# A change to a kernel

A Trainium2 kernel in raw Bass. Each change is traced through the code before it is run; then its result is given, and at the end why.

## The inputs

From the reference program:

~~~python
kernel_name = 'mk_seq_preln_d1_jaxref_r8_177d91'
~~~

The reference program's inputs, by name, type and shape:

~~~text
L0_attn_x: float32 [4, 1024, 128]
L0_attn_W_x: float32 [128, 96]
L0_attn_W_dt: float32 [64, 128]
L0_attn_b_dt: float32 [128]
L0_attn_A_log: float32 [128, 16]
L0_attn_D: float32 [128]
L0_attn_W_out: float32 [128, 128]
L0_attn_b_out: float32 [128]
L0_ffn_routing_W: float32 [8, 128]
L0_ffn_expert_bias: float32 [8]
L0_ffn_sW1: float32 [128, 64]
L0_ffn_sb1: float32 [64]
L0_ffn_sW2: float32 [64, 128]
L0_ffn_sb2: float32 [128]
L0_ffn_rW1: float32 [8, 128, 64]
L0_ffn_rb1: float32 [8, 64]
L0_ffn_rW2: float32 [8, 64, 128]
L0_ffn_rb2: float32 [8, 128]
~~~

## The kernel

This version passes the check below. Parts that the changes do not touch are left out, as marked.

~~~python
from contextlib import ExitStack
import concourse.bass as bass
from concourse import mybir
ALU = mybir.AluOpType
ACT = mybir.ActivationFunctionType
AX = mybir.AxisListType
F32 = mybir.dt.float32
I32 = mybir.dt.int32
BF16 = mybir.dt.bfloat16
P = 128
FREE = 1
LN_EPS = 1e-5
LOG_TINY = 27.631021115928547
UNDERFLOW = -104.0
# ... lines 15 to 24 stand in the diff
    B, L, DM = x.shape
    R = W_dt.shape[0]
    N = A_log.shape[1]
    E, _, H = rW1.shape
    T = L // P
    TT = TAIL // P
    TH = T // 2
    HT = TH * P
    TB = B * TT
    J = T // TT
    U = 2 * J
    UA = U - 2
    NB = E * H // P
    NK = NB + 1
    EB = P // H
    GR = 3 * E + 1
    KX = H + GR
    SEG = TAIL + 1
    assert DM == P and H == 64 and N == 16 and L % HT == 0 and B == 4
    offs, total = [], 0
    for _, ns, w, _ in CLASSES:
# ... lines 46 to 52 stand in the diff
            return ctx.enter_context(nc.sbuf_tensor(name, shape, dt))
        def sem(name):
            return ctx.enter_context(nc.semaphore(name))
        bank = ctx.enter_context(nc.psum_tensor("bank", [P, 8, 512], F32))
# ... lines 57 to 68 left out
        cwout = sb("cwout", [P, P])
        alog = sb("alog", [P, N])
        aneg = sb("aneg", [P, N])
        aval = sb("aval", [P, N])
        dcol = sb("dcol", [P, 1])
        bdt = sb("bdt", [P, 1])
        bout = sb("bout", [P, P])
# ... lines 76 to 84 left out
        xa = sb("xa", [P, J, B, TT, P])
        ra = sb("ra", [P, J, B, TT, P])
        tst = sb("tst", [P, TB, 6])
        tmv = sb("tmv", [P, TB, 2])
        trs = sb("trs", [P, TB])
        txn = sb("txn", [P, TB, P])
        txT = sb("txT", [P, TB, P])
# ... lines 92 to 94 left out
        tdl = sb("tdl", [P, B, SEG])
        tsu = sb("tsu", [P, B, SEG])
        tw = sb("tw", [P, B, TAIL])
        tbc = sb("tbc", [P, TB, 2 * N])
        gprod = sb("gprod", [P, N, B])
        gmax = sb("gmax", [P, 1])
        gmx1 = sb("gmx1", [1, 1])
# ... lines 102 to 107 stand in the diff
        rs1 = sb("rs1", [P, UA, TH])
        xT1 = sb("xT1", [P, 2, TH, P])
        st2 = sb("st2", [P, 2, TH, 6])
        mv2 = sb("mv2", [P, 2, TH, 2])
        rs2 = sb("rs2", [P, 2, TH])
        xn2 = sb("xn2", [P, 2, TH, P])
# ... lines 114 to 148 left out
        gmv = sb("gmv", [P, T, 2])
        grs = sb("grs", [P, T])
# ... lines 151 to 154 left out
        def sems(names):
            return [sem(n) for n in names.split()]
        ld_wx, ld_wout, ld_small, ld_bout, ld_ffn1, ld_ffn2, ld_rw = \
            sems("ld_wx ld_wout ld_small ld_bout ld_ffn1 ld_ffn2 ld_rw")
        ld_x = [sem(f"ld_x{j}") for j in range(J)]
        stored = sems("stored0 stored1")
        zeroed, consts, consts2, picked, wxT_t, wxT_c, wcomb_p, wcomb_c, rwT_p, rwT_c, dwout_c, avg_p, cwout_c = \
            sems("zeroed consts consts2 picked wxT_t wxT_c wcomb_p wcomb_c rwT_p rwT_c dwout_c avg_p cwout_c")
# ... lines 163 to 170 stand in the diff
        g_zero, g_su, g_w, g_col, g_BC, g_a, g_s, g_v, g_h, g_hs, g_zc, g_y, g_o, g_res, g_yT = \
            sems("g_zero g_su g_w g_col g_BC g_a g_s g_v g_h g_hs g_zc g_y g_o g_res g_yT")
        s_st, s_mv, s_ve, s_rs, s_o, s_x1 = sems("s_st s_mv s_ve s_rs s_o s_x1")
        n_st, n_mv, n_ve, n_rs, n_xn = sems("n_st n_mv n_ve n_rs n_xn")
        turned, turn_read = sems("turned turn_read")
        r_p, r_lg, r_ab, r_ex, r_ln, r_pos, r_u, r_u1, r_rc, r_l1, r_q, r_tq, r_spq, r_sp, r_lnsp, r_act = \
            sems("r_p r_lg r_ab r_ex r_ln r_pos r_u r_u1 r_rc r_l1 r_q r_tq r_spq r_sp r_lnsp r_act")
# ... lines 178 to 180 left out
        f_up, f_silu, f_gT, f_cf, f_g, f_dn, f_out = sems("f_up f_silu f_gT f_cf f_g f_dn f_out")
# ... lines 182 to 185 left out
        GENERAL = 1
# ... lines 187 to 190 left out
        def past(eng, semaphore, count):
            if not (isinstance(count, int) and count <= 0):
                eng.wait_ge(semaphore, count)
# ... lines 194 to 196 left out
        def unit(t, u):
            h = B // 2 * (u % 2)
            return t[:, u // 2, h:h + B // 2, :, :].rearrange("p b s d -> p (b s) d")
# ... lines 200 to 211 stand in the diff
            _, ns, w, _ = CLASSES[c]
            return t[:, offs[c]:offs[c] + ns * B * w]
        def wide(t, c):
            _, ns, w, _ = CLASSES[c]
            return flat(t, c).rearrange("p (n b w) -> p n b w", n=ns, b=B)
        def chunk(t, c, i):
            v = flat(t, c)
            return v[:, ROWS * i:min(ROWS * (i + 1), v.shape[1])]
        yT = wide(fv, 0)[:, 0]
        banks = bank[:, :, :].rearrange("p k n -> p (k n)")
        def psum_class(c):
            _, ns, w, first = CLASSES[c]
# ... lines 224 to 227 left out
        def _(sp):
# ... lines 229 to 261 left out
        def _(pool):
# ... lines 263 to 269 left out
            pool.memset(logt[:, :], LOG_TINY).then_inc(consts, 1)
            pool.memset(mask[:, :], 1.0).then_inc(zeroed, 1)
            pool.memset(tdl[:, :, TAIL:SEG], 0.0).then_inc(consts, 1)
            pool.wait_ge(zeroed, 2)
            pool.memset(mask[:, TAIL::SEG], 0.0).then_inc(consts, 1)
            def inv_sqrt(rs, mv, n, mv_ready, sum_ready, ready, u):
                pool.wait_ge(mv_ready, u + 1)
# ... lines 277 to 327 stand in the diff
            for e in range(E):
                pool.memset(ramp[:, e:e + 1], float(E - e)).then_inc(consts2, 1)
            pool.wait_ge(zeroed, 4)
            pool.affine_select(out=identb[:, :], in_=identb[:, :], compare_op=ALU.not_equal, fill=1.0,
                               base=0, pattern=[[-1, P]], channel_multiplier=1).then_inc(consts2, 1)
            for i in range(3):
                if i:
                    pool.wait_ge(picked, i)
# ... lines 336 to 345 stand in the diff
                pool.tensor_scalar(lgr[:, :, :], lg[:, :, :], 0.0, None, ALU.max).then_inc(r_pos, 1)
                pool.wait_ge(r_ex, v)
                pool.tensor_scalar(lgu[:, :, :], lge[:, :, :], 1.0, -1.0, ALU.add, ALU.add).then_inc(r_u, 1)
                pool.wait_ge(r_u, v)
                pool.tensor_scalar(lgu[:, :, :], lgu[:, :, :], TINY, None, ALU.max).then_inc(r_u1, 1)
                pool.wait_ge(r_ln, v)
                pool.tensor_scalar(lgq[:, :, :], lga[:, :, :], TINY, None, ALU.add).then_inc(r_l1, 1)
                pool.wait_ge(r_rc, v)
                pool.wait_ge(r_l1, v)
                pool.tensor_tensor(lgq[:, :, :], lgq[:, :, :], lgu[:, :, :], ALU.mult).then_inc(r_q, 1)
                pool.wait_ge(r_q, v)
                pool.tensor_tensor(lgq[:, :, :], lgq[:, :, :], lge[:, :, :], ALU.mult).then_inc(r_tq, 1)
                pool.wait_ge(r_tq, v)
                pool.wait_ge(r_pos, v)
                pool.tensor_tensor(lgq[:, :, :], lgq[:, :, :], lgr[:, :, :], ALU.add).then_inc(r_spq, 1)
                pool.wait_ge(r_spq, v)
                pool.tensor_scalar(lsp[:, :, :], lgq[:, :, :], LEAST, None, ALU.max).then_inc(r_sp, 1)
            sums = [0]
            def add(dst, a, b):
                pool.tensor_tensor(dst, a, b, ALU.add).then_inc(t_sum, 1)
                sums[0] += 1
# ... lines 367 to 402 stand in the diff
            pool.sem_inc(t_yall, 1)
            norm2(6)
            norm2(7)
            softplus(3)
        @block.scalar
        def _(act):
# ... lines 409 to 426 left out
            def evac1(u):
                past(act, s_o, u - 1)
                turn_out("first", u, xT1[:, u % 2, :, :].rearrange("p t q -> p (t q)"))
# ... lines 430 to 457 left out
            logarithm(0)
            logarithm(1)
# ... lines 460 to 465 stand in the diff
                    act.wait_ge(multiplied, 1 + sum(q[1] >= MANY for q in CLASSES[:c]))
                    op = act.activation(flat(dst, c), flat(dst, c), func, **bias)
                else:
                    for n in range(ns):
                        op = act.activation(wide(dst, c)[:, n], src, func,
                                            scale=aval[:, k0 + n:k0 + n + 1], **bias)
                op.then_inc(ready, 1)
            act.wait_ge(t_dl, 2)
# ... lines 474 to 482 stand in the diff
                    act.wait_ge(g_tp, b + 1)
                    act.copy(gxT[:, :, :].rearrange("p t q -> p (t q)"), two(0)).then_inc(g_xT, 1)
# ... lines 485 to 494 left out
                    with act.Fori(0, N) as n:
                        i = N * b + n
                        act.wait_ge(g_col, 3 * i + 3)
                        act.wait_ge(g_h, i + FREE)
                        act.activation(gd[:, :], gdl[:, 0:L], ACT.Exp, scale=gan[:, :]).then_inc(g_a, 1)
                        act.wait_ge(g_hs, i + FREE)
# ... lines 501 to 517 stand in the diff
                act.wait_ge(r_lg, v)
                act.activation(lga[:, :, :], lg[:, :, :], ACT.Abs).then_inc(r_ab, 1)
# ... lines 520 to 523 left out
            def roots(j):
                v = j + 1
                act.wait_ge(r_sp, v)
                act.activation(lga[:, :, :], lsp[:, :, :], ACT.Ln).then_inc(r_lnsp, 1)
                act.wait_ge(r_lnsp, v)
                act.activation(gact[:, :, :], lga[:, :, :], ACT.Exp, scale=0.5).then_inc(r_act, 1)
                act.preload_act_table_set("silu_and_others")
# ... lines 531 to 536 left out
            def silu(u, k):
                act.wait_ge(f_up, NK * u + k + 1)
                src = bank[:, 2 + (NK * u + k) % 2, :]
                if k < NB:
                    past(act, f_g, NB * (u - 1) + k + 1)
                    act.activation(hs[:, k, :], src, ACT.Silu, bias=b1[:, k:k + 1]).then_inc(f_silu, 1)
                else:
                    past(act, f_dn, u - 1)
# ... lines 545 to 568 stand in the diff
        def _(pe):
            pe.wait_ge(consts, 2)
            pe.wait_ge(ld_wx, 32)
            pe.transpose(bank[0:R, 7, 0:P], wx[:, 0:R], ident[:, :]).then_inc(wxT_t, 1)
            pe.wait_ge(wxT_c, 1)
            pe.matmul(bank[:, 2, 0:P], wxT[:, :], wdt[:, :], start=True, stop=True).then_inc(wcomb_p, 1)
            pe.wait_ge(dwout_c, 1)
            pe.matmul(bank[:, 4, 0:P], average[:, :], dwout[:, :], start=True, stop=True).then_inc(avg_p, 1)
            def turn(kind, u, tile, ready, count):
                pe.wait_ge(ready, count)
                past(pe, turn_read, turn_no(kind, u) - 1)
                for t in range(TH):
                    mm = pe.transpose(bank[:, 0, P * t:P * t + P], tile(t), ident[:, :])
                mm.then_inc(turned, 1)
            def turn1(u):
                turn("first", u, lambda t: unit(xa, u)[:, t, :], ld_x[u // 2], 16 * B)
            def turn2(u):
                turn("second", u, lambda t: xn2[:, u % 2, t, :], n_xn, u + 1)
            def turn_gates(u):
                pe.wait_ge(r_cf, u // 2 + 1)
                pe.wait_ge(turn_read, turn_no("gates", u) - 1)
                for t in range(TH):
                    mm = pe.matmul(bank[0:GR, 0, P * t:P * t + P], g3[:, u // 2 % 2, TH * (u % 2) + t, :],
                                   identb[:, :], start=True, stop=True)
                mm.then_inc(turned, 1)
# ... lines 594 to 607 stand in the diff
                        q = TH * (u - UA) + t
                        pe.matmul(dst, txT[:, q, :], dwout[:, :], start=True, stop=False)
                        mm = pe.matmul(dst, yT[:, q // TT, P * (q % TT):P * (q % TT) + P], wout[:, :],
                                       start=False, stop=True)
                mm.then_inc(s_o, 1)
            for k in range(2):
                for j in range(TB // 2):
                    q = TB // 2 * k + j
                    pe.wait_ge(t_xn, q + 1)
                    mm = pe.transpose(bank[:, 5 + k, P * j:P * j + P], txn[:, q, :], ident[:, :])
                mm.then_inc(t_tp, 1)
            turn1(0)
            pe.wait_ge(wcomb_c, 1)
            for k in range(2):
                pe.wait_ge(t_xT, k + 1)
# ... lines 623 to 639 stand in the diff
                pe.wait_ge(turn_read, 4)
                pe.wait_ge(s_x1, 2)
                pe.wait_ge(t_bc, 1)
                with pe.Fori(0, B) as b:
                    pe.wait_ge(g_xn, b + 1)
                    for t in range(T):
                        mm = pe.transpose(banks[:, P * t:P * t + P], gxn[:, t, :], ident[:, :])
                    mm.then_inc(g_tp, 1)
                    pe.wait_ge(g_xT, b + 1)
                    for k in range(2):
                        mm = pe.matmul(bank[:, 2 + k, :], wcomb[:, :],
# ... lines 651 to 653 left out
                    for t in range(T):
                        mm = pe.matmul(bank[:, 4, 2 * N * t:2 * N * (t + 1)], gxT[:, t, :],
# ... lines 656 to 658 left out
                    with pe.Fori(0, N) as n:
# ... lines 660 to 662 left out
                        for s in range(2):
                            for t in range(T):
                                mm = pe.transpose(banks[:, 1024 * (1 + s) + P * t:1024 * (1 + s) + P * t + P],
# ... lines 666 to 668 left out
                    for t in range(T):
                        mm = pe.matmul(banks[:, 3072 + P * t:3072 + P * t + P], gy[:, t, :], wout[:, :],
# ... lines 671 to 673 left out
            def spread(c, column, dst, first, last):
                k0, ns, w, _ = CLASSES[c]
                rows = min(w, P)
                lo = P - rows
                for at in range(first, last, rows):
                    n, b, s = at // w // B, at // w % B, at % w // P
                    src = tbc[lo:P, TT * b + TT - max(1, w // P) + s, column + k0 + n:column + k0 + n + 1]
                    mm = pe.transpose(dst[:, at - first:at - first + rows], src.to_broadcast([rows, P]),
                                      ident[lo:P, lo:P])
                return mm
# ... lines 684 to 693 stand in the diff
                past(pe, r_lg, u // 2)
                at = TH * E * (u % 2)
                for t in range(TH):
                    mm = pe.matmul(bank[:, 7, at + E * t:at + E * t + E], xT2[:, u % 4, P * t:P * t + P],
                                   rwT[:, :], start=True, stop=True)
                mm.then_inc(r_p, 1)
            def up(u, k):
                j = NK * u + k
                m = P if k < NB else H
                past(pe, f_silu, j - 1)
                pe.matmul(bank[0:m, 2 + j % 2, :], w1[:, P * k:P * k + m], xT2[:, u % 4, :],
                          start=True, stop=True).then_inc(f_up, 1)
            def gates_up(u, k):
                j = NB * u + k
                if k == 0:
                    pe.wait_ge(f_gT, u + 1)
                past(pe, f_g, j - 1)
# ... lines 711 to 789 stand in the diff
                dve.sem_inc(used, FREE)
            dve.wait_ge(ld_x[J - 1], 16 * B)
            for b in range(B):
                for s in range(TT):
                    q = TT * b + s
                    dve.bn_stats(tst[:, q, :], xa[:, J - 1, b, s, :]).then_inc(t_st, 1)
            for q in range(TB):
# ... lines 797 to 809 left out
            def stats1(u):
                dve.wait_ge(ld_x[u // 2], 16 * B)
                moments(u, xa, st1, mv1, u, s_st, s_mv)
            def stats2(u):
                moments(u, ra, st2, mv2, u % 2, n_st, n_mv)
            def scale2(u):
                if u >= 2:
                    dve.wait_ge(turned, turn_no("second", u - 2))
                dve.wait_ge(n_rs, u + 1)
                for t in range(TH):
                    q = dve.tensor_scalar(xn2[:, u % 2, t, :], unit(ra, u)[:, t, :], mv2[:, u % 2, t, 0:1],
                                          rs2[:, u % 2, t:t + 1], ALU.subtract, ALU.mult)
                q.then_inc(n_xn, 1)
            dve.wait_ge(t_rs, 1)
            for q in range(TB):
                dve.tensor_scalar(txn[:, q, :], xa[:, J - 1, q // TT, q % TT, :], tmv[:, q, 0:1],
                                  trs[:, q:q + 1], ALU.subtract, ALU.mult).then_inc(t_xn, 1)
            dve.wait_ge(avg_p, 1)
            dve.wait_ge(dwout_c, 1)
# ... lines 829 to 834 stand in the diff
                else:
                    dve.wait_ge(t_ab, 1)
# ... lines 837 to 842 stand in the diff
                seqs = slice(B // 2 * k, B // 2 * (k + 1))
                dve.wait_ge(t_ln, k + 1)
                dve.tensor_tensor(tdl[:, seqs, 0:TAIL], tre[:, seqs, :], tab[:, seqs, :], ALU.add)\
                   .then_inc(t_dl, 1)
                dve.wait_ge(t_dl, k + 1)
                backwards = slice(B // 2 * SEG - 1, None, -1)
                dve.tensor_tensor_scan(tsu[:, seqs, :].rearrange("p b w -> p (b w)")[:, backwards],
# ... lines 850 to 854 left out
            for c, (k0, ns, w, _) in enumerate(CLASSES):
                gp = dve.tensor_tensor(gprod[:, k0:k0 + ns, :],
                                       aval[:, k0:k0 + ns].unsqueeze(2).to_broadcast([P, ns, B]),
                                       tsu[:, :, TAIL - w].unsqueeze(1).to_broadcast([P, ns, B]), ALU.mult)
            gp.then_inc(t_gp, 1)
            dve.wait_ge(t_gp, 1)
            dve.tensor_reduce(gmax[:, :], gprod[:, :, :].rearrange("p n b -> p (n b)"), AX.X, ALU.max)\
               .then_inc(t_gm, 1)
            dve.wait_ge(t_gt, 1)
# ... lines 864 to 884 stand in the diff
                for j in range(J):
                    dve.wait_ge(ld_x[j], 16 * B)
                dve.wait_ge(res_init, UA)
                dve.memset(gdl[:, L:L + 1], 0.0).then_inc(g_zero, 1)
                with dve.Fori(0, B) as b:
                    for t in range(T):
                        dve.bn_stats(gst[:, t, :], xa[:, t // TT, b, t % TT, :]).then_inc(g_st, 1)
# ... lines 892 to 942 left out
            def scan_inputs(c):
                _, ns, w, _ = CLASSES[c]
                dve.wait_ge(t_w, 1)
                dve.wait_ge(t_B, c + 1)
                dve.tensor_tensor(wide(fv, c), psum_class(c).rearrange("p (n b w) -> p n b w", n=ns, b=B),
                                  tw[:, :, TAIL - w:TAIL].unsqueeze(1).to_broadcast([P, ns, B, w]),
                                  ALU.mult).then_inc(t_v, 1)
            def scan(c):
                dve.wait_ge(t_v, c + 1)
# ... lines 952 to 963 stand in the diff
                dve.tensor_tensor(dst[:, :, :], a, b, op).then_inc(ready, 1)
                dve.wait_ge(ready, v)
            def most(dst, src, ready, v):
                dve.tensor_reduce(dst[:, :], src[:, :, :], AX.X, ALU.max).then_inc(ready, 1)
                dve.wait_ge(ready, v)
            def choose(j):
# ... lines 970 to 991 left out
            def settle(j):
                v = j + 1
                dve.wait_ge(r_act, v)
                small(ALU.mult, gval, oh1[:, :, :], gact[:, :, :], r_val, v)
                if j >= 2:
                    dve.wait_ge(turned, turn_no("gates", 2 * j - 3))
                part = [g3[:, j % 2, :, E * i:E * (i + 1)] for i in range(3)]
                dve.tensor_copy(part[0], gval[:, :, :]).then_inc(r_hi, 1)
                dve.wait_ge(r_hi, v)
                small(ALU.subtract, grest, gval[:, :, :], part[0], r_rem, v)
                dve.tensor_copy(part[1], grest[:, :, :]).then_inc(r_mid, 1)
                dve.wait_ge(r_mid, v)
                dve.tensor_tensor(part[2], grest[:, :, :], part[1], ALU.subtract).then_inc(r_cf, 1)
            def gate(u, k):
                j = NB * u + k
                past(dve, f_dn, u - 1)
                dve.wait_ge(f_cf, j + 1)
                dve.wait_ge(f_silu, NK * u + k + 1)
                dve.tensor_tensor(gt[:, u % 2, k, :], hs[:, k, :], bank[:, 4 + j % 2, :], ALU.mult)\
                   .then_inc(f_g, 1)
            def residual2(u):
                dve.wait_ge(f_dn, u + 1)
                past(dve, stored[u % 2], 16 * B // 2 * (u // 2))
                dve.tensor_tensor(yo[:, u % 2, :, :], unit(ra, u),
                                  bank[:, 6, :].rearrange("p (t q) -> p t q", t=TH), ALU.add)\
                   .then_inc(f_out, 1)
            stats2(0)
            stats2(1)
            scan_inputs(0)
            scale2(0)
# ... lines 1022 to 1065 stand in the diff
_INS = ['L0_attn_x', 'L0_attn_W_x', 'L0_attn_W_dt', 'L0_attn_b_dt', 'L0_attn_A_log', 'L0_attn_D',
        'L0_attn_W_out', 'L0_attn_b_out', 'L0_ffn_routing_W', 'L0_ffn_expert_bias', 'L0_ffn_sW1',
        'L0_ffn_sb1', 'L0_ffn_sW2', 'L0_ffn_sb2', 'L0_ffn_rW1', 'L0_ffn_rb1', 'L0_ffn_rW2', 'L0_ffn_rb2']
def kernel(**inputs):
# ... lines 1070 to 1079 left out
    shape = arrays["in_L0_attn_x"].shape
# ... lines 1081 to 1084 left out
~~~

## The check

Each version is built for the chip and then run in the instruction-level simulator with its race detector on. The run must end, and the outputs must be finite and agree with the reference within bounds. A version can fail by a data race, a semaphore race, a deadlock, NaN or inf, wrong values, a read of memory that it has not written, or a refusal by the build. The simulator fills memory that was never written with NaN and refuses most reads of bytes that still belong to an earlier tile.

## Change 1, to the kernel above

~~~diff
--- before.py
+++ after.py
@@ -15,10 +15,9 @@
 TAKEN = -1e30
 TINY = 1e-30
 LEAST = 1e-18
-CLASSES = [(0, 1, 256, 2), (1, 2, 128, 4), (3, 4, 64, 2), (7, 8, 32, 4), (15, 1, 32, 6)]
+CLASSES = [(0, 1, 256, 2), (1, 2, 128, 4), (3, 4, 64, 4), (7, 8, 32, 4), (15, 1, 32, 4)]
 TAIL = 256
 ROWS = 512
-C_CHUNKS = [2, 2, 3, 2]
 MANY = 8
 def build(nc, x, W_x, W_dt, b_dt, A_log, D, W_out, b_out, routing_W, expert_bias,
           sW1, sb1, sW2, sb2, rW1, rb1, rW2, rb2, out):
@@ -46,7 +45,7 @@
         offs.append(total)
         total += ns * B * w
     CHUNKS = [(c, i) for c, (_, ns, w, _) in enumerate(CLASSES) for i in range(-(-ns * B * w // ROWS))]
-    assert sum(C_CHUNKS) == len(CHUNKS) and 2 * len(C_CHUNKS) == U
+    assert len(CHUNKS) == 9 and U == 8
     ctx = ExitStack()
     with ctx:
         def sb(name, shape, dt=F32):
@@ -102,6 +101,7 @@
         flag = sb("flag", [1, 1], I32)
         fa = sb("fa", [P, total])
         fs = sb("fs", [P, total])
+        cs = sb("cs", [P, 2, ROWS])
         fv = sb("fv", [P, total])
         st1 = sb("st1", [P, UA, TH, 6])
         mv1 = sb("mv1", [P, UA, TH, 2])
@@ -163,8 +163,8 @@
         aneg_c, aval_c, res_init = sems("aneg_c aval_c res_init")
         t_st, t_mv, t_ve, t_rs, t_xn, t_tp, t_xT, t_z, t_ab, t_ex, t_re, t_ln, t_dl, t_su, t_w = \
             sems("t_st t_mv t_ve t_rs t_xn t_tp t_xT t_z t_ab t_ex t_re t_ln t_dl t_su t_w")
-        t_bcp, t_bc, t_gp, t_gm, t_gt, t_g1, t_flag, t_B, t_C, t_v, t_pa, t_ps, t_a, t_a0, t_s, t_h, t_hs = \
-            sems("t_bcp t_bc t_gp t_gm t_gt t_g1 t_flag t_B t_C t_v t_pa t_ps t_a t_a0 t_s t_h t_hs")
+        t_bcp, t_bc, t_gp, t_gm, t_gt, t_g1, t_flag, t_B, t_C, t_v, t_pa, t_ps, t_a, t_a0, t_s, t_h, t_cs, t_cw = \
+            sems("t_bcp t_bc t_gp t_gm t_gt t_g1 t_flag t_B t_C t_v t_pa t_ps t_a t_a0 t_s t_h t_cs t_cw")
         t_zc, t_sum, t_yall = sems("t_zc t_sum t_yall")
         g_st, g_mv, g_ve, g_rs, g_xn, g_tp, g_xT, g_z, g_bcp, g_bc, g_ab, g_ex, g_re, g_ln, g_dl = \
             sems("g_st g_mv g_ve g_rs g_xn g_tp g_xT g_z g_bcp g_bc g_ab g_ex g_re g_ln g_dl")
@@ -200,12 +200,14 @@
         def seq(v):
             return v.rearrange("p j s d -> p (j s) d")
         TURNS = [("first", 0), ("first", 1), ("first", 2), ("first", 3), ("second", 0), ("second", 1),
-                 ("first", 4), ("first", 5), ("gates", 0)]
+                 ("first", 4), ("gates", 0), ("first", 5)]
         for u in range(U):
             if u % 2 and u + 1 < U:
                 TURNS += [("second", u + 1), ("second", u + 2)]
             if u + 1 < U:
                 TURNS += [("gates", u + 1)]
+        def out_bank(u):
+            return 6 if u == 1 else 1
         def turn_no(kind, u):
             return TURNS.index((kind, u)) + 1
         def flat(t, c):
@@ -277,51 +279,6 @@
                 pool.tensor_tensor(rs, mv, epsv[:, 0:n], ALU.add).then_inc(sum_ready, 1)
                 pool.wait_ge(sum_ready, u + 1)
                 pool.tensor_tensor(rs, rs, mhalf[:, 0:n], ALU.pow).then_inc(ready, 1)
-            pool.wait_ge(consts, 4)
-            inv_sqrt(trs[:, :], tmv[:, :, 1], TB, t_mv, t_ve, t_rs, 0)
-            def norm1(u):
-                inv_sqrt(rs1[:, u, :], mv1[:, u, :, 1], TH, s_mv, s_ve, s_rs, u)
-            def norm2(u):
-                inv_sqrt(rs2[:, u % 2, :], mv2[:, u % 2, :, 1], TH, n_mv, n_ve, n_rs, u)
-            def with_bias(u):
-                pool.wait_ge(ld_x[u // 2], 16 * B)
-                pool.tensor_tensor(unit(ra, u), unit(xa, u),
-                                   bout[:, :].unsqueeze(1).to_broadcast([P, TH, P]),
-                                   ALU.add).then_inc(res_init, 1)
-            norm1(0)
-            pool.wait_ge(ld_bout, 16)
-            for u in range(4):
-                with_bias(u)
-            norm1(1)
-            pool.wait_ge(t_dl, 2)
-            pool.wait_ge(t_xT, 2)
-            pool.tensor_tensor(tw[:, :, :], tdl[:, :, 0:TAIL],
-                               txT[:, :, :].rearrange("p (b s) q -> p b (s q)", b=B),
-                               ALU.mult).then_inc(t_w, 1)
-            def times_A(dst, src, c, ready):
-                k0, ns, w, _ = CLASSES[c]
-                pool.tensor_tensor(wide(dst, c), src.unsqueeze(1).to_broadcast([P, ns, B, w]),
-                                   aval[:, k0:k0 + ns].unsqueeze(2).unsqueeze(3).to_broadcast([P, ns, B, w]),
-                                   ALU.mult).then_inc(ready, 1)
-            pool.wait_ge(aval_c, 1)
-            many = [c for c in range(len(CLASSES)) if CLASSES[c][1] >= MANY]
-            for c in many:
-                times_A(fa, tdl[:, :, TAIL - CLASSES[c][2]:TAIL], c, t_pa)
-            pool.wait_ge(t_su, 2)
-            for c in many:
-                times_A(fs, tsu[:, :, SEG - CLASSES[c][2]:SEG], c, t_ps)
-            for u in range(4, UA):
-                with_bias(u)
-            pool.wait_ge(t_flag, 1)
-            with pool.If(pool.value_load(flag[0:1, 0:1], min_val=0, max_val=1) == GENERAL):
-                with pool.Fori(0, B) as b:
-                    inv_sqrt(grs[:, :], gmv[:, :, 1], T, g_mv, g_ve, g_rs, b)
-                pool.wait_ge(g_res, 2 * B)
-            norm2(0)
-            norm2(1)
-            for c, (_, ns, w, _) in enumerate(CLASSES):
-                pool.wait_ge(t_a, c + 1)
-                pool.memset(flat(fa, c)[:, 0::w], 0.0).then_inc(t_a0, 1)
             pool.memset(identb[:, :], 0.0).then_inc(zeroed, 1)
             pool.memset(pick[:, :, :], 0.0).then_inc(zeroed, 1)
             pool.memset(g3[:, :, :, GR - 1:GR], 1.0).then_inc(consts2, 1)
@@ -336,10 +293,66 @@
                 pool.affine_select(out=pick[:, :, :], in_=pick[:, :, :], compare_op=ALU.not_equal, fill=1.0,
                                    base=-E * i, pattern=[[-1, E], [0, H]], channel_multiplier=1)\
                     .then_inc(picked, 1)
+            pool.wait_ge(consts, 4)
+            inv_sqrt(trs[:, :], tmv[:, :, 1], TB, t_mv, t_ve, t_rs, 0)
+            def norm1(u):
+                inv_sqrt(rs1[:, u, :], mv1[:, u, :, 1], TH, s_mv, s_ve, s_rs, u)
+            def norm2(u):
+                inv_sqrt(rs2[:, u % 2, :], mv2[:, u % 2, :, 1], TH, n_mv, n_ve, n_rs, u)
+            def with_bias(u):
+                pool.wait_ge(ld_x[u // 2], 16 * B)
+                pool.tensor_tensor(unit(ra, u), unit(xa, u),
+                                   bout[:, :].unsqueeze(1).to_broadcast([P, TH, P]),
+                                   ALU.add).then_inc(res_init, 1)
+            pool.wait_ge(ld_bout, 16)
+            with_bias(0)
+            with_bias(1)
+            norm1(0)
+            norm1(1)
+            with_bias(2)
+            with_bias(3)
+            with_bias(4)
+            norm1(2)
+            with_bias(5)
+            def times_A(dst, src, c, ready):
+                k0, ns, w, _ = CLASSES[c]
+                pool.tensor_tensor(wide(dst, c), src.unsqueeze(1).to_broadcast([P, ns, B, w]),
+                                   aval[:, k0:k0 + ns].unsqueeze(2).unsqueeze(3).to_broadcast([P, ns, B, w]),
+                                   ALU.mult).then_inc(ready, 1)
+            pool.wait_ge(t_dl, 2)
+            pool.wait_ge(aval_c, 1)
+            many = [c for c in range(len(CLASSES)) if CLASSES[c][1] >= MANY]
+            for c in many:
+                times_A(fa, tdl[:, :, TAIL - CLASSES[c][2]:TAIL], c, t_pa)
+            pool.wait_ge(t_su, 2)
+            for c in many:
+                times_A(fs, tsu[:, :, SEG - CLASSES[c][2]:SEG], c, t_ps)
+            pool.wait_ge(t_dl, 2)
+            pool.wait_ge(t_xT, 2)
+            pool.tensor_tensor(tw[:, :, :], tdl[:, :, 0:TAIL],
+                               txT[:, :, :].rearrange("p (b s) q -> p b (s q)", b=B),
+                               ALU.mult).then_inc(t_w, 1)
+            pool.wait_ge(t_flag, 1)
+            with pool.If(pool.value_load(flag[0:1, 0:1], min_val=0, max_val=1) == GENERAL):
+                with pool.Fori(0, B) as b:
+                    inv_sqrt(grs[:, :], gmv[:, :, 1], T, g_mv, g_ve, g_rs, b)
+                pool.wait_ge(g_res, 2 * B)
+            norm1(3)
+            norm2(0)
+            norm2(1)
+            for c, (_, ns, w, _) in enumerate(CLASSES):
+                pool.wait_ge(t_a, c + 1)
+                pool.memset(flat(fa, c)[:, 0::w], 0.0).then_inc(t_a0, 1)
+            def weight_C(q):
+                c, i = CHUNKS[q]
+                pool.wait_ge(t_s, c + 1)
+                pool.wait_ge(t_cs, q + 1)
+                v = chunk(fs, c, i)
+                pool.tensor_tensor(v, v, cs[:, q % 2, 0:v.shape[1]], ALU.mult).then_inc(t_cw, 1)
             def weigh(c):
                 pool.wait_ge(t_h, c + 1)
-                pool.wait_ge(t_s, c + 1)
-                pool.tensor_tensor(flat(fa, c), flat(fv, c), flat(fs, c), ALU.mult).then_inc(t_hs, 1)
+                pool.wait_ge(t_cw, sum(q <= c for q, _ in CHUNKS))
+                pool.tensor_tensor(flat(fv, c), flat(fv, c), flat(fs, c), ALU.mult).then_inc(t_zc, 1)
             def softplus(j):
                 v = j + 1
                 pool.wait_ge(r_lg, v)
@@ -367,36 +380,39 @@
                 pool.wait_ge(t_sum, sums[0])
             def sum_class(c):
                 _, ns, w, _ = CLASSES[c]
-                pool.wait_ge(t_zc, sum(q <= c for q, _ in CHUNKS))
+                pool.wait_ge(t_zc, c + 1)
                 v = wide(fv, c)
                 n = ns
                 while n > 1:
                     n //= 2
                     add(v[:, 0:n], v[:, 0:n], v[:, n:2 * n])
                 add(yT[:, :, TAIL - w:TAIL], yT[:, :, TAIL - w:TAIL], v[:, 0])
-            norm1(2)
-            norm1(3)
+            weight_C(0)
+            weight_C(1)
+            softplus(0)
+            for q in range(2, 6):
+                weight_C(q)
+            norm2(2)
+            norm2(3)
+            for q in range(6, len(CHUNKS)):
+                weight_C(q)
             weigh(0)
-            softplus(0)
+            softplus(1)
             norm1(4)
             norm1(5)
             weigh(1)
-            norm2(2)
-            norm2(3)
-            weigh(2)
-            softplus(1)
-            weigh(3)
-            weigh(4)
-            pool.wait_ge(t_zc, sum(c == 0 for c, _ in CHUNKS))
             sum_class(1)
             norm2(4)
             norm2(5)
             with_bias(6)
             with_bias(7)
+            weigh(2)
             sum_class(2)
+            weigh(3)
+            sum_class(3)
+            weigh(4)
+            sum_class(4)
             softplus(2)
-            sum_class(3)
-            sum_class(4)
             with pool.If(pool.value_load(flag[0:1, 0:1], min_val=0, max_val=1) == GENERAL):
                 pool.tensor_copy(yT, gtail[:, :, :]).then_inc(g_yT, 1)
                 stop_for(pool, g_yT, 1)
@@ -460,6 +476,7 @@
             act.wait_ge(t_bcp, 1)
             act.copy(tbc[:, :, :].rearrange("p t n -> p (t n)"), bank[:, 4, 0:TB * 2 * N]).then_inc(t_bc, 1)
             evac1(1)
+            evac1(2)
             def per_state(c, dst, src, func, multiplied, ready, **bias):
                 k0, ns, w, _ = CLASSES[c]
                 if ns >= MANY:
@@ -474,9 +491,8 @@
             act.wait_ge(aval_c, 1)
             for c, (_, _, w, _) in enumerate(CLASSES):
                 per_state(c, fa, tdl[:, :, TAIL - w:TAIL], ACT.Exp, t_pa, t_a)
-                if c == 0:
-                    evac1(2)
-            evac1(3)
+                if c == 1:
+                    evac1(3)
             act.wait_ge(t_flag, 1)
             with act.If(act.value_load(flag[0:1, 0:1], min_val=0, max_val=1) == GENERAL):
                 with act.Fori(0, B) as b:
@@ -501,17 +517,25 @@
                         act.activation(gs[:, :], gsu[:, 1:L + 1], ACT.Sigmoid, scale=gan[:, :],
                                        bias=logt[:, :]).then_inc(g_s, 1)
                 act.wait_ge(g_res, 2 * B)
+            def C_out(q):
+                act.wait_ge(t_C, q + 1)
+                past(act, t_cw, q - 1)
+                n = chunk(fs, *CHUNKS[q]).shape[1]
+                act.copy(cs[:, q % 2, 0:n], bank[:, 6, 0:n]).then_inc(t_cs, 1)
             act.wait_ge(t_su, 2)
             act.wait_ge(consts, 5)
             for c, (_, _, w, _) in enumerate(CLASSES):
                 per_state(c, fs, tsu[:, :, SEG - w:SEG], ACT.Sigmoid, t_ps, t_s, bias=logt[:, :])
-                if c == 1:
+                if c == 0:
                     act.wait_ge(rwT_p, 1)
                     act.copy(rwT[:, :], bank[:, 7, 0:E]).then_inc(rwT_c, 1)
+                if c == 1:
+                    C_out(0)
                 if c == 2:
                     evac2(0)
                 if c == 3:
                     evac2(1)
+            C_out(1)
             def exponents(j):
                 v = j + 1
                 act.preload_act_table_set("natural_log_exp_and_others")
@@ -545,24 +569,30 @@
                     act.activation(gt[0:H, u % 2, k, :], src[0:H, :], ACT.Silu,
                                    bias=b1[0:H, k:k + 1]).then_inc(f_silu, 1)
             exponents(0)
+            roots(0)
+            C_out(2)
             evac1(4)
-            roots(0)
-            evac1(5)
+            C_out(3)
             gates_out(0)
+            C_out(4)
             act.wait_ge(ld_ffn1, 16 * (NB + 3))
             for u in range(U):
                 ahead = u % 2 and u + 1 < U
+                silu(u, 0)
                 if ahead:
                     evac2(u + 1)
-                silu(u, 0)
+                silu(u, 1)
                 if ahead:
                     evac2(u + 2)
-                silu(u, 1)
-                if ahead:
                     exponents((u + 1) // 2)
                     roots((u + 1) // 2)
                 for k in range(2, NK):
+                    if u == 0:
+                        C_out(3 + k)
                     silu(u, k)
+                if u == 0:
+                    C_out(8)
+                    evac1(5)
                 if u + 1 < U:
                     gates_out(u + 1)
         @block.tensor
@@ -594,14 +624,12 @@
             def attn_out(u):
                 if u < UA:
                     pe.wait_ge(turn_read, turn_no("first", u))
+                else:
+                    pe.wait_ge(t_yall, 1)
+                if u != 1:
                     past(pe, s_x1, u)
-                elif u == UA:
-                    pe.wait_ge(t_yall, 1)
-                    pe.wait_ge(t_zc, len(CHUNKS))
-                else:
-                    pe.wait_ge(s_x1, u)
                 for t in range(TH):
-                    dst = bank[:, 1, P * t:P * t + P]
+                    dst = bank[:, out_bank(u), P * t:P * t + P]
                     if u < UA:
                         mm = pe.matmul(dst, xT1[:, u % 2, t, :], cwout[:, :], start=True, stop=True)
                     else:
@@ -623,17 +651,17 @@
                 pe.matmul(bank[:, 2 + k, :], wcomb[:, :],
                           txT[:, TB // 2 * k:TB // 2 * (k + 1), :].rearrange("p t q -> p (t q)"),
                           start=True, stop=True).then_inc(t_z, 1)
+            attn_out(0)
             pe.wait_ge(cwout_c, 1)
             for q in range(TB):
                 mm = pe.matmul(bank[:, 4, 2 * N * q:2 * N * (q + 1)], txT[:, q, :], wx[:, R:R + 2 * N],
                                start=True, stop=True)
             mm.then_inc(t_bcp, 1)
             turn1(1)
-            attn_out(0)
+            attn_out(1)
             turn1(2)
             pe.wait_ge(t_gm, 1)
             pe.transpose(bank[0:1, 7, 0:P], gmax[:, :], ident[:, :]).then_inc(t_gt, 1)
-            attn_out(1)
             turn1(3)
             pe.wait_ge(t_flag, 1)
             with pe.If(pe.value_load(flag[0:1, 0:1], min_val=0, max_val=1) == GENERAL):
@@ -684,10 +712,10 @@
             def spread_C(q):
                 c, i = CHUNKS[q]
                 if q:
-                    pe.wait_ge(t_zc, q)
+                    pe.wait_ge(t_cs, q)
                 else:
-                    pe.wait_ge(s_x1, UA)
-                spread(c, N, bank[:, 1, :], ROWS * i, min(ROWS * (i + 1), CLASSES[c][1] * B * CLASSES[c][2]))\
+                    pe.wait_ge(s_x1, 2)
+                spread(c, N, bank[:, 6, :], ROWS * i, min(ROWS * (i + 1), CLASSES[c][1] * B * CLASSES[c][2]))\
                     .then_inc(t_C, 1)
             def router(u):
                 pe.wait_ge(turn_read, turn_no("second", u))
@@ -711,79 +739,89 @@
                 pe.matmul(bank[:, 4 + j % 2, :],
                           pick[:, EB * k:EB * (k + 1), :].rearrange("p e h -> p (e h)"),
                           gT[:, u % 2, :], start=True, stop=True).then_inc(f_cf, 1)
-            def down(u, tiles_of):
-                if 0 in tiles_of:
-                    pe.wait_ge(f_g, NB * (u + 1))
-                    pe.wait_ge(f_silu, NK * (u + 1))
-                    pe.wait_ge(turn_read, turn_no("gates", u))
-                    past(pe, f_out, u)
-                for t in tiles_of:
+            def down(u):
+                pe.wait_ge(f_g, NB * (u + 1))
+                pe.wait_ge(f_silu, NK * (u + 1))
+                pe.wait_ge(turn_read, turn_no("gates", u))
+                past(pe, f_out, u)
+                for t in range(TH):
                     for k in range(NK):
                         rows = P if k < NB else KX
                         mm = pe.matmul(bank[:, 6, P * t:P * t + P], gt[0:rows, u % 2, k, P * t:P * t + P],
                                        w2[0:rows, k, :], start=(k == 0), stop=(k == NK - 1))
-                if TH - 1 in tiles_of:
-                    mm.then_inc(f_dn, 1)
+                mm.then_inc(f_dn, 1)
             pe.wait_ge(ld_rw, 32)
             pe.transpose(bank[:, 7, 0:E], rw[:, :], ident[0:E, 0:E]).then_inc(rwT_p, 1)
             pe.wait_ge(t_bc, 1)
-            for c, (_, ns, w, first) in enumerate(CLASSES):
-                if c in (2, 3):
-                    pe.wait_ge(t_v, c - 1)
+            def spread_B(c):
+                _, ns, w, first = CLASSES[c]
+                if c >= 2:
+                    pe.wait_ge(t_v, c)
                 spread(c, 0, banks[:, ROWS * first:], 0, ns * B * w).then_inc(t_B, 1)
-                if c == 1:
-                    turn2(0)
-                    turn2(1)
+            spread_B(0)
+            spread_B(1)
+            spread_C(0)
+            turn2(0)
+            turn2(1)
             pe.wait_ge(rwT_c, 1)
             router(0)
             router(1)
+            spread_C(1)
+            spread_B(2)
+            pe.wait_ge(ld_ffn1, 16 * (NB + 3))
+            pe.wait_ge(t_v, 1)
+            up(0, 0)
+            up(0, 1)
+            spread_C(2)
             attn_out(2)
+            spread_B(3)
             turn1(4)
-            attn_out(3)
-            turn1(5)
-            attn_out(4)
-            attn_out(5)
-            pe.wait_ge(ld_ffn1, 16 * (NB + 3))
+            spread_C(3)
+            pe.wait_ge(consts2, 2 + E)
+            spread_B(4)
+            turn_gates(0)
+            spread_C(4)
             pe.wait_ge(ld_ffn2, 16 * (NB + 5))
+            pe.wait_ge(picked, 3)
             pe.wait_ge(t_v, len(CLASSES))
-            pe.wait_ge(consts2, 2 + E)
-            turn_gates(0)
-            pe.wait_ge(picked, 3)
-            done = 0
             for u in range(U):
                 ahead = u % 2 and u + 1 < U
-                chunks = C_CHUNKS[u] if u < len(C_CHUNKS) else 0
+                if u == UA - 2:
+                    attn_out(UA)
+                if u:
+                    up(u, 0)
                 if ahead:
                     turn2(u + 1)
-                if chunks > 0:
-                    spread_C(done)
-                if u == UA - 2:
-                    attn_out(UA)
-                up(u, 0)
+                if u:
+                    up(u, 1)
                 if ahead:
                     turn2(u + 2)
-                up(u, 1)
+                if u == 1:
+                    attn_out(4)
                 if ahead:
                     router(u + 1)
                     router(u + 2)
-                if chunks > 1:
-                    spread_C(done + 1)
+                if u == 2:
+                    attn_out(5)
                 if u == UA - 2:
                     attn_out(UA + 1)
+                if u == 1:
+                    pe.wait_ge(t_cs, len(CHUNKS))
                 if u:
-                    down(u - 1, range(TH // 2))
-                if chunks > 2:
-                    spread_C(done + 2)
-                if u:
-                    down(u - 1, range(TH // 2, TH))
-                done += chunks
+                    down(u - 1)
                 for k in range(NB):
                     gates_up(u, k)
                     if k + 2 < NK:
                         up(u, k + 2)
+                    if u == 0:
+                        spread_C(5 + k)
+                        if k == 1:
+                            attn_out(3)
+                if u == 0:
+                    turn1(5)
                 if u + 1 < U:
                     turn_gates(u + 1)
-            down(U - 1, range(TH))
+            down(U - 1)
         @block.vector
         def _(dve):
             for used in (g_h, g_hs, g_zc):
@@ -829,6 +867,21 @@
             dve.tensor_tensor(cwout[:, :], dwout[:, :], bank[:, 4, 0:P], ALU.subtract).then_inc(cwout_c, 1)
             for u in range(4):
                 stats1(u)
+            def residual1(u):
+                dve.wait_ge(s_o, u + 1)
+                dve.wait_ge(res_init, u + 1)
+                r = unit(ra, u)
+                if u < UA:
+                    dve.wait_ge(s_rs, u + 1)
+                    for t in range(TH):
+                        q = dve.scalar_tensor_tensor(out=r[:, t, :],
+                                                     in0=bank[:, out_bank(u), P * t:P * t + P],
+                                                     scalar=rs1[:, u, t:t + 1], in1=r[:, t, :],
+                                                     op0=ALU.mult, op1=ALU.add)
+                else:
+                    q = dve.tensor_tensor(r, r, bank[:, 1, :].rearrange("p (t q) -> p t q", t=TH), ALU.add)
+                q.then_inc(s_x1, 1)
+                dve.wait_ge(s_x1, u + 1)
             for k in (1, 0):
                 if k:
                     dve.wait_ge(t_z, 2)
@@ -837,6 +890,7 @@
                 dve.wait_ge(ld_small, 32)
                 dve.tensor_scalar(tre[:, B // 2 * k:B // 2 * (k + 1), :].rearrange("p b w -> p (b w)"),
                                   bank[:, 2 + k, :], bdt[:, :], 0.0, ALU.add, ALU.max).then_inc(t_re, 1)
+            residual1(0)
             dve.wait_ge(t_re, 2)
             dve.wait_ge(consts, 7)
             for k in range(2):
@@ -864,21 +918,6 @@
             dve.tensor_reduce(gmx1[:, :], bank[0:1, 7, 0:P], AX.X, ALU.max).then_inc(t_g1, 1)
             dve.wait_ge(t_g1, 1)
             dve.tensor_scalar(flag[:, :], gmx1[:, :], UNDERFLOW, None, ALU.is_ge).then_inc(t_flag, 1)
-            def residual1(u):
-                dve.wait_ge(s_o, u + 1)
-                dve.wait_ge(res_init, u + 1)
-                r = unit(ra, u)
-                if u < UA:
-                    dve.wait_ge(s_rs, u + 1)
-                    for t in range(TH):
-                        q = dve.scalar_tensor_tensor(out=r[:, t, :], in0=bank[:, 1, P * t:P * t + P],
-                                                     scalar=rs1[:, u, t:t + 1], in1=r[:, t, :],
-                                                     op0=ALU.mult, op1=ALU.add)
-                else:
-                    q = dve.tensor_tensor(r, r, bank[:, 1, :].rearrange("p (t q) -> p t q", t=TH), ALU.add)
-                q.then_inc(s_x1, 1)
-                dve.wait_ge(s_x1, u + 1)
-            residual1(0)
             residual1(1)
             dve.wait_ge(t_flag, 1)
             with dve.If(dve.value_load(flag[0:1, 0:1], min_val=0, max_val=1) == GENERAL):
@@ -952,12 +991,6 @@
                 dve.wait_ge(t_a0, c + 1)
                 dve.tensor_tensor_scan(flat(fv, c), flat(fa, c), flat(fv, c), 0.0, ALU.mult, ALU.add)\
                    .then_inc(t_h, 1)
-            def times_C(q):
-                c, i = CHUNKS[q]
-                dve.wait_ge(t_C, q + 1)
-                dve.wait_ge(t_hs, c + 1)
-                v = chunk(fv, c, i)
-                dve.tensor_tensor(v, chunk(fa, c, i), bank[:, 1, 0:v.shape[1]], ALU.mult).then_inc(t_zc, 1)
             def over_experts(t):
                 return t[:, :].unsqueeze(2).to_broadcast([P, T, E])
             def small(op, dst, a, b, ready, v):
@@ -1022,44 +1055,54 @@
             scale2(1)
             scan_inputs(1)
             stats1(4)
-            stats1(5)
-            scan(0)
-            scan_inputs(2)
             dve.wait_ge(ld_rw, 32)
             dve.wait_ge(consts2, 1 + E)
             choose(0)
+            scan_inputs(2)
             residual1(2)
+            settle(0)
             scan_inputs(3)
             scan_inputs(4)
+            gate(0, 0)
+            gate(0, 1)
+            residual1(3)
+            stats2(2)
+            gate(0, 2)
+            stats2(3)
+            gate(0, 3)
+            scale2(2)
+            scale2(3)
+            stats1(5)
+            scan(0)
+            choose(1)
             scan(1)
-            settle(0)
-            residual1(3)
+            settle(1)
+            residual2(0)
+            gate(1, 0)
+            gate(1, 1)
             scan(2)
+            gate(1, 2)
+            gate(1, 3)
             residual1(4)
+            stats2(4)
+            residual1(5)
+            stats2(5)
             scan(3)
-            residual1(5)
+            scale2(4)
+            scale2(5)
             scan(4)
-            done = 0
-            for u in range(U):
-                chunks = C_CHUNKS[u] if u < len(C_CHUNKS) else 0
-                ahead = u % 2 and u + 1 < U
-                if ahead:
+            for u in range(2, U):
+                if u % 2 and u + 1 < U:
                     choose((u + 1) // 2)
-                for q in range(done, done + chunks):
-                    times_C(q)
-                done += chunks
-                if ahead:
                     settle((u + 1) // 2)
                 if u == UA - 2:
                     residual1(UA)
+                    stats2(UA)
                     residual1(UA + 1)
-                if u % 2 == 0 and u + 2 < U:
-                    stats2(u + 2)
-                    stats2(u + 3)
-                    scale2(u + 2)
-                    scale2(u + 3)
-                if u:
-                    residual2(u - 1)
+                    stats2(UA + 1)
+                    scale2(UA)
+                    scale2(UA + 1)
+                residual2(u - 1)
                 for k in range(NB):
                     gate(u, k)
             residual2(U - 1)
~~~

### Trace

1. Hunks in order.
- CLASSES: first bank of class 2 goes 2→4 and of class 4 goes 6→4. `C_CHUNKS` goes; an assert expects 9 chunks.
- New SBUF buffer `cs` [P,2,512]. Semaphore `t_hs` becomes `t_cs`, `t_cw`.
- TURNS: "gates" 0 now precedes "first" 5. New `out_bank` (bank 6 for u=1, else 1).
- Pool: constants move earlier; biases, norms and `tw` are reordered; new `weight_C`; `weigh` now writes `fv` and increments `t_zc`.
- ACT: `C_out` copies bank 6 to `cs`; evacuations and silu are reordered.
- PE: `attn_out` waits change and its calls move; `spread_C` goes to bank 6; `spread_B` is a function; `down` is no longer split.
- DVE: `residual1(0)` is earlier, `times_C` goes, and the main sequence is unrolled.

2. Chunks and banks. Class sizes are 1024, 1024, 1024, 1024 and 128 columns, so there are 2+2+2+2+1 = 9 chunks and the assert holds. Classes 1, 2 and 3 fill banks 4-5; class 4 uses 128 columns of bank 4. `if c >= 2: pe.wait_ge(t_v, c)` makes class 2 wait for 2, class 3 for 3, class 4 for 4. DVE runs `scan_inputs` 0 to 4 in order, so each predecessor has been read. `up(0, 0)` takes bank 2 after `pe.wait_ge(t_v, 1)`, when class 0 has been read. `gates_up` enters banks 4-5 after `t_v` = 5. Closed.

3. Bank 6. The `txn` transposes used it; PE waited `t_xT` 2 before `attn_out(1)`. `residual1(1)` reads bank 6 and brings `s_x1` to 2; `spread_C(0)` waits for that. `spread_C(q)` waits `t_cs` q, and `down(0)` follows `pe.wait_ge(t_cs, len(CHUNKS))`. Each reuse follows its reader.

4. Turn numbering. PE issues first 0-3, second 0-1, first 4, gates 0, first 5, gates 1, second 2-3, gates 2. TURNS gives 1-9, then gates 1 = 10, second 2-3 = 11-12, gates 2 = 13. The printed ACT calls match from `evac1(1)` on. `evac1(5)` needs `s_o` 4: `attn_out(3)` is issued at u=0, k=1, before `turn1(5)`. Agreement.

5. `cs` slots. `C_out(q)` waits `t_cw` q-1, so chunk q-2 has left slot q%2. `weight_C(q)` waits `t_cs` q+1 and `t_s` c+1. `weigh(c)` waits `t_cw` for all its chunks: 2, 4, 6, 8, 9. Only Pool rewrites `fs` after the Sigmoid. Each buffer has its writer before its reader.

6. Is there a cycle around chunks and gates? `C_out(1)` needs no `t_cw`, so ACT reaches `exponents(0)`; Pool does `weight_C(0)`, `weight_C(1)`, then `softplus(0)`; `roots(0)` follows, then `C_out(2)` with `t_cw` 1. At u=0, PE issues `spread_C(5)` after `t_cs` 5, given by `C_out(4)` ahead of the silu loop. `attn_out(3)` follows `spread_C(6)`, which needs `t_cs` 6 from `C_out(5)`, which needs `t_cw` 4. DVE's `residual1(3)` then proceeds. `C_out(8)` needs `t_cw` 7, hence Pool's `norm2(2)` and `norm2(3)`, hence `stats2(3)` after `gate(0, 2)`; that gate needs silu 3 and `f_cf` 3, both issued earlier. No cycle.

7. Middle and last trips. At u=1 `choose(1)` needs routers 2 and 3, after `turn2(2)` and `turn2(3)`; `scale2(2)` and `scale2(3)` precede it. `softplus(1)` follows `weigh(0)`, which needs `scan(0)`, placed before `choose(1)`. `attn_out(4)` waits `s_x1` 4, from `residual1(3)`; `attn_out(5)` at u=2 waits 5, from `residual1(4)` after `gate(1, 3)`. At u=4 `attn_out(6)` waits `t_yall`, after `softplus(2)` and every `sum_class`; `attn_out(7)` waits `s_x1` 7. The sequence drains.

8. First `attn_out`. Before, `attn_out(0)` stood after `turn1(1)`, below `pe.wait_ge(cwout_c, 1)`. Now the order is the z matmuls, `attn_out(0)`, then `pe.wait_ge(cwout_c, 1)`. Its matmul reads `cwout[:, :]` as moving operand. The writer is DVE's `dve.tensor_tensor(cwout[:, :], dwout[:, :], bank[:, 4, 0:P], ALU.subtract).then_inc(cwout_c, 1)`. Does some other wait order them? PE has by then passed `t_xn` 8, `wcomb_c` 1, `t_xT` 2 and, inside `attn_out(0)`, `turn_read` 1; `past(pe, s_x1, 0)` emits nothing.

9. Each of these in turn. The `t_xn` increments sit ahead of the `cwout` instruction on DVE, so 8 says nothing of it. `t_xT` follows from `t_tp`, which follows from `t_xn`. `wcomb_c` releases the z matmuls; its increment is in left-out lines, but the z results themselves precede DVE's later work. `turn_read` 1 comes from the ACT evacuation of `turn1(0)`, which needs only `ld_x[0]`; the position of `evac1(0)` is left out. Had ACT waited on `t_re` first, the order would follow indirectly; no printed line shows that. The Trainium skill's overview says the engines run in parallel and synchronize only through semaphores, so time spent on PE does not order the read.

10. Would the result differ? DVE probably writes `cwout` well before PE arrives, so values would likely be right and not NaN, but a race detector looks at ordering. Bank 4 stays safe: the BC matmuls remain below the `cwout_c` wait.

11. Remaining: `residual1(0)` earlier on DVE needs `res_init` 1 and `s_rs` 1; Pool does `with_bias(0)` and then `norm1(0)` before its `t_dl` wait, so there is no cycle in the printed lines. `res_init` reaches 6 before the general branch. `cs` adds 4096 bytes per partition; the total cannot be formed. `weight_C` and `weigh` on Pool touch SBUF only, and bank 6 is read by ACT and DVE, which the engines allow.

12. Weighing: slots, banks, turns and cycles close. What stands is the read of `cwout` by `attn_out(0)` ahead of the wait that covered it, with no printed ordering to the DVE write. The forecast is a data race on `cwout`; the remaining doubt is the unseen place of `evac1(0)`.

Verdict before the run: it fails with a data race (chance of passing: 30 in 100).

### Result

The version failed with a data race.

~~~text
RaceCondition: Single-core race (core 0)
READ(cwout) without proper synchronization with prior op WRITE(cwout) which is DVE instruction #26, but this READ is only synchronized with DVE instructions through #25.
Prior Instruction I-1727 : DVE TensorTensor wait:S[dwout_c]>=1 out=[dt.float32@cwout_set:[[128, 128], [1, 128]]] in=[dt.float32@dwout_set:[[128, 128], [1, 128]], dt.float32@bank_set+2048:[[4096, 128], [1, 128]]] op=AluOpType.subtract  update:S[cwout_c]++1
Current Instruction I-853 :  PE Matmult wait:S[turn_read]>=1 out=[dt.float32@bank_set+512:[[4096, 128], [1, 128]]] in=[dt.float32@cwout_set:[[128, 128], [1, 128]], dt.float32@xT1_set:[[1024, 128], [1, 128]]] start_tensor_calc=True stop_tensor_calc=True tile_size=(128, 128) tile_position=(0, 0) 
~~~

## Trying a fix

Step 8 found this fault. The READ is `attn_out(0)`'s Matmult I-853 on PE, carrying wait `turn_read` >= 1; the WRITE is DVE TensorTensor I-1727, DVE instruction #26, which increments `cwout_c`. PE is ordered only through #25, so the existing `cwout_c` wait must precede `attn_out(0)`.

~~~diff
--- before.py
+++ after.py
@@ -652,6 +652,6 @@
                           txT[:, TB // 2 * k:TB // 2 * (k + 1), :].rearrange("p t q -> p (t q)"),
                           start=True, stop=True).then_inc(t_z, 1)
+            pe.wait_ge(cwout_c, 1)
             attn_out(0)
-            pe.wait_ge(cwout_c, 1)
             for q in range(TB):
                 mm = pe.matmul(bank[:, 4, 2 * N * q:2 * N * (q + 1)], txT[:, q, :], wx[:, R:R + 2 * N],
~~~

The wait now orders `attn_out(0)` and every later reader after the `cwout` write, and still covers bank 4. DVE needs only `avg_p`, `dwout_c` and earlier work for that write, and PE issued the averaging matmul before, so no cycle arises. `residual1(0)` comes later on DVE. No count or buffer changes. The remaining risk is a second fault that the early stop hid in the reordered chunk, gate or scan sequences. Chance of passing: 83 in 100.

The patched version passed the check.

The run confirms that the reordered `cwout_c` wait cures the race in the simulator; the patched version was not run on a chip. No semaphore or extra wait is added, and the wait still guards bank 4. `attn_out(0)` keeps its earlier place, ahead of the BC matmuls and `turn1(1)`, and gives up only the chance to start before `cwout` is written.

## Why change 1 failed

The deciding rule, in the Trainium skill's architecture overview, is that engines run in parallel and only semaphores order them, so a chip is exposed too. In the passing kernel the `cwout_c` wait stood first, followed by the BC matmuls, `turn1(1)` and then `attn_out(0)`. Without that wait above the call nothing guarantees that DVE writes first.

The trace in hindsight. The forecast was right, and by the reported cause. Steps 8 and 9 decided it: the first found the moved call above its wait, the second tested the substitutes. Step 8's list of passed waits, which step 9 takes one by one, is not complete: among others it leaves out `wxT_c` 1 and `dwout_c` 1, which PE also waits for at its start. The `dwout_c` increment releases the `cwout` write and so cannot order it. Step 9 rested on left-out lines for `evac1(0)` and the `wcomb_c` increment; the message settles both doubts, since it shows that no wait PE had passed covers the write. Step 10's remark on the values is a guess and remains not run. The patched version, which differs from the failing one in the place of this wait alone, supports the closings of steps 2 to 7 in the simulator.

To carry over. When a call is moved earlier on an engine's queue past a semaphore wait, list every operand the call reads or writes and check that a wait still above it orders the call after each earlier conflicting access by another engine. That wait may count the access's own increment or one that is ordered after it, also through another engine. An increment by an earlier instruction of the same engine is not enough.
